# A change to a kernel

A Trainium2 kernel in raw Bass. Each change is traced through the code before it is run; then its result is given, and at the end why.

## The inputs

The reference program's inputs, by name, type and shape:

~~~text
x: float32 [64, 64, 256]
ctx_2048: float32 [64, 64, 256]
mask_BxS2_ff1: float32 [64, 64]
g_xattn: float32 [2]
g_ffn: float32 [2]
L0_xattn_Wq: float32 [64, 64]
L0_xattn_bq: float32 [64]
L0_xattn_Wk: float32 [64, 64]
L0_xattn_bk: float32 [64]
L0_xattn_Wv: float32 [64, 64]
L0_xattn_bv: float32 [64]
L0_xattn_Wo: float32 [64, 64]
L0_xattn_bo: float32 [64]
L0_ffn_router_w: float32 [256, 8]
L0_ffn_gate_proj: float32 [8, 256, 128]
L0_ffn_up_proj: float32 [8, 256, 128]
L0_ffn_down_proj: float32 [8, 128, 256]
L1_xattn_Wq: float32 [256, 256]
L1_xattn_bq: float32 [256]
L1_xattn_Wk: float32 [256, 256]
L1_xattn_bk: float32 [256]
L1_xattn_Wv: float32 [256, 256]
L1_xattn_bv: float32 [256]
L1_xattn_Wqf: float32 [64, 16]
L1_xattn_Wkf: float32 [64, 16]
L1_xattn_Wo: float32 [256, 256]
L1_xattn_bo: float32 [256]
L1_ffn_ln_w: float32 [256]
L1_ffn_ff_ln_w: float32 [256]
L1_ffn_wq: float32 [256, 2048]
L1_ffn_wk: float32 [256, 512]
L1_ffn_wv: float32 [256, 512]
L1_ffn_wo: float32 [2048, 256]
L1_ffn_wg: float32 [256, 16]
L1_ffn_w1: float32 [16, 256, 256]
L1_ffn_w3: float32 [16, 256, 256]
L1_ffn_w2: float32 [16, 256, 256]
~~~

## The kernel

This version passes the check below. Parts that the changes do not touch are left out, as marked.

~~~python
from contextlib import ExitStack
import numpy as np
import concourse.bass as bass
from concourse import mybir
fp32 = mybir.dt.float32
fp32r = mybir.dt.float32r
ALU = mybir.AluOpType
ACT = mybir.ActivationFunctionType
AX = mybir.AxisListType.X
BATCH, SEQ, DIM = 64, 64, 256
ROWS = BATCH * SEQ
PART = 128
# ... lines 13 to 23 left out
def past(eng, sem, count):
    if not (isinstance(count, int) and count <= 0):
        eng.wait_ge(sem, count)
# ... lines 27 to 42 left out
class Router:
# ... lines 44 to 126 left out
    def scale(self, act, g, row):
# ... lines 128 to 131 left out
        for i in range(self.GRP):
# ... lines 133 to 136 left out
            else:
                act.activation(self.rows[:, t, :], row(t), ACT.Copy, scale=self.rstd[:, i:i + 1]).then_inc(self.row_ready, 1)
# ... lines 139 to 145 left out
    def keep_turned(self, act, n, src, ht):
        act.wait_ge(self.t_ready, n + 1)
        past(act, self.s_ready, n // self.pieces)
        act.activation(ht, src, ACT.Copy).then_inc(self.ht_ready, 1)
# ... lines 150 to 159 left out
    def keep_scores(self, act, g, tiles, src):
# ... lines 161 to 163 left out
        act.activation(self.score[:, g * tiles:(g + 1) * tiles, 0:self.EXPERTS],
                       src.rearrange("p (t e) -> p t e", t=tiles), ACT.Copy).then_inc(self.score_out, 1)
# ... lines 166 to 189 left out
        mm = pe.matmul(ranks, self.tri[:], self.picked[:], start=True, stop=False)
# ... lines 191 to 194 left out
    def keep_ranks(self, act, src):
        act.wait_ge(self.rank_ready, 1)
        act.activation(self.kept[:], src[:, 0:self.EXPERTS * (self.n + 1)], ACT.Copy).then_inc(self.rank_out, 1)
# ... lines 198 to 237 left out
    def keep_map(self, act, src):
        act.wait_ge(self.map_ready, 1)
        act.activation(self.map_row[:], src[0:1, 0:self.blocks], ACT.Copy).then_inc(self.map_out, 1)
# ... lines 241 to 257 left out
            dve.tensor_tensor(same, self.key[:], self.top8[:, :, k:k + 1].to_broadcast([PART, n, E]), ALU.is_equal
                              ).then_inc(route, ticks.one())
            dve.wait_ge(route, ticks.n)
            dve.tensor_tensor(same, same, weight[:], ALU.mult).then_inc(route, ticks.one())
            dve.wait_ge(route, ticks.n)
            dve.tensor_reduce(self.wk[:, :, k], same, AX, ALU.add).then_inc(self.wk_ready, 1)
            dve.wait_ge(self.wk_ready, k + 1)
        dve.wait_ge(self.map_out, 1)
        dve.tensor_scalar_min(self.expert, self.map_row[:], float(E - 1)).then_inc(self.expert_ready, 1)
    def send(self, pool, first, last):
        to = self.c["moe_rows"][self.h]
        if first == 0:
            pool.wait_ge(self.idx_ready, 1)
        for n in range(first, min(last, self.n * self.TOP)):
            t, k = divmod(n, self.TOP)
            pool.indirect_dma_start(
                out=to, out_offset=bass.IndirectOffsetOnAxis(ap=self.slot[:, t, k:k + 1], axis=0),
                in_=self.rows[:, t, :], in_offset=None, bounds_check=self.blocks * PART - 1, oob_is_err=False
            ).then_inc(self.sent, 16)
    def tables(self, nc):
        made = lambda n, s, d: nc.dram_tensor(f"{self.stage}_{n}", s, d, kind="Internal").ap()
        self.out = self.c[self.stage + "_tables"] = (made("slots", (PART, self.n, self.TOP), U32),
                                                     made("weights", (PART, self.n, self.TOP), fp32),
                                                     made("block_experts", (1, self.blocks), U32))
    def leave(self, sp):
        sp.wait_ge(self.idx_ready, 1)
        sp.dma_start(self.out[0], self.slot).then_inc(self.saved, 16)
        sp.wait_ge(self.wk_ready, self.TOP)
        sp.dma_start(self.out[1], self.wk).then_inc(self.saved, 16)
        sp.wait_ge(self.expert_ready, 1)
        sp.dma_start(self.out[2], self.expert).then_inc(self.saved, 16)
    def finish(self, sp):
        sp.wait_ge(self.saved, 48)
        sp.wait_ge(self.sent, 16 * self.n * self.TOP)
CLEAR = 768
CLEARS, MORE = (16, 11), 5
def stage_softmax_attention(nc, x_in, x_out, ctx, c):
    HEADS, GROUPS, KC, T, HALF, PAIRS = 16, 4, 8, 256, 2, 8
    SPLIT = 3 * KC
    LOAD, RING, KEEP = 4, 16, 4
    ROUTED, STRETCH, SENDS = MOE_TILES["moe0"][0], 4, 4
    st = ExitStack()
    sb = lambda n, s, d=fp32: st.enter_context(nc.sbuf_tensor("soft_" + n, s, d))
    sem = lambda n: nc.alloc_semaphore("soft_" + n)
    with st:
        w_in = sb("w_in", [PART, 5, PART])
        w_out = sb("w_out", [PART, PART])
        cos_t, sin_t = sb("cos", [PART, 2 * T]), sb("sin", [PART, 2 * T])
        cols = sb("cols", [PART, 8])
        ident_f, ident = sb("ident_f", [PART, PART]), sb("ident", [PART, PART], fp32r)
        gate, shift = sb("gate", [PART, 1]), sb("shift", [PART, 1])
        half_neg = sb("half_neg", [PART, 1])
        blank = sb("blank", [PART, CLEAR // PART * DIM])
        xt, ct = sb("xt", [PART, RING, T]), sb("ct", [PART, RING, T])
        stats, mv = sb("stats", [PART, 6]), sb("mv", [PART, 2])
        var_eps, rstd, low = sb("var_eps", [PART, 1]), sb("rstd", [PART, 1]), sb("low", [PART, 1])
        xn = sb("xn", [PART, 2, T])
        by_cos, by_sin = sb("by_cos", [PART, 2 * T]), sb("by_sin", [PART, 2 * T])
        roped = sb("roped", [PART, 2 * T])
        parts = sb("parts", [PART, 2, 4, T], fp32r)
        rep = sb("rep", [PART, 4, GROUPS, 2 * T], fp32r)
        top = sb("top", [PART, 2, HALF, PART], fp32r)
        peak = sb("peak", [PART, 2, T], fp32r)
        vaug = sb("vaug", [PART, 4, HALF, HEADS, 32])
        prob = sb("prob", [PART, 4, 2, 2 * T])
        o_raw = sb("o_raw", [PART, 2, GROUPS, T])
        packed, sums = sb("packed", [PART, 2, T]), sb("sums", [PART, 2, T])
        rsum, on = sb("rsum", [PART, T]), sb("on", [PART, 2, T])
        y, xo = sb("y", [PART, 2, T]), sb("xo", [PART, KEEP, T])
# ... lines 327 to 334 stand in the diff
        last = moe_blocks(MOE_TILES["moe1"][1], 16, 4) * PART
        c["moe_ys"] = nc.dram_tensor("moe_ys", (last, DIM), fp32, kind="Internal").ap()
        blanks += [c["moe_ys"][last - (n + 1) * CLEAR:last - n * CLEAR, :] for n in range(MORE)]
        const_in, zeroed, gate_ready, shift_ready = sem("const_in"), sem("zeroed"), sem("gate"), sem("shift")
        ident_ready, rep_init, bias_mm = sem("ident"), sem("rep_init"), sem("bias_mm")
        x_in_s, c_in_s = ([sem(f"{n}{i}") for i in range(RING // LOAD)] for n in ("x", "c"))
        stats_ready, var_ready, rstd_ready, xn_ready = sem("stats"), sem("var"), sem("rstd"), sem("xn")
        low_ready = sem("low")
        qk_ready, qkrot_ready, v_ready = sem("qk"), sem("qkrot"), sem("v")
        cos_done, sin_done, roped_ready = sem("cosd"), sem("sind"), sem("roped")
        hi_ready, lo_ready, vaug_ready = sem("hi"), sem("lo"), sem("vaug")
        rep_in, peak_in = [sem(f"rep{i}") for i in range(4)], [sem(f"peak{i}") for i in range(2)]
        a_ready, a_done, peak_ready = sem("a"), sem("a_done"), sem("peak_out")
        b_ready, prob_ready, pv_done, o_out = sem("b"), sem("prob"), sem("pv"), sem("o_out")
        pack_in = [sem(f"pack{i}") for i in range(2)]
        rsum_ready, on_ready, wo_ready = sem("rsum"), sem("on"), sem("wo")
        y_ready, xo_ready = sem("y"), sem("xo")
        stored = [sem(f"stored{i}") for i in range(KEEP)]
        cleared = [sem(f"cleared{i}") for i in range(2)]
        route.tables(nc)
        NCONST = 6
        REP, PACK = 16 * 12, 16 * 8
        live = lambda n: 0 <= n < TILES
        routed = lambda n: 0 <= n < ROUTED
        RANK = ROUTED + 6
        every = range(-5, TILES + 3)
        def pair(k):
            return k // 2, (2 * (k % 2), 2 * (k % 2) + 1)
        with nc.Block() as block:
            @block.sync
            def _(sp):
                for dst, src in ((w_in, c["sa_w_in"]), (w_out, c["sa_w_out"]), (cos_t, c["sa_cos"]),
                                 (sin_t, c["sa_sin"]), (cols, c["sa_cols"]), (ident_f, c["ident"])):
                    sp.dma_start(dst[:], src).then_inc(const_in, 16)
                def load(m):
                    past(sp, xo_ready, LOAD * (m - 3))
                    past(sp, v_ready, LOAD * (m - 3))
                    at = slice(LOAD * (m % 4), LOAD * (m % 4) + LOAD)
                    for buf, src, done in ((xt, x_in, x_in_s), (ct, ctx, c_in_s)):
                        sp.dma_start(buf[:, at, :], src[LOAD * m:LOAD * (m + 1)].rearrange("t p d -> p t d")
                                     ).then_inc(done[m % 4], 16)
                load(0)
                load(1)
                route.load(sp)
                sp.wait_ge(zeroed, 6)
                for i in every:
                    if 0 <= i < len(blanks):
                        sp.dma_start(blanks[i].rearrange("(p r) d -> p (r d)", p=PART), blank[:]).then_inc(cleared[int(i >= CLEARS[0])], 16)
                    n = i + 3
                    if live(n):
                        sp.wait_ge(lo_ready, n + 1)
                        sp.wait_ge(hi_ready, n + 1)
                        sp.wait_ge(rep_init, 1)
                        past(sp, b_ready, 2 * PAIRS * (n - 3))
                        for j in range(4):
                            of = slice(32 * j, 32 * j + 32)
                            for row, which in ((0, slice(1, 4, 2)), (KC, slice(1, 3)), (2 * KC, slice(0, 4, 3))):
                                to = slice(32 * j + row, 32 * j + row + KC)
                                sp.dma_start(rep[to, n % 4, :, :].bitcast(fp32), parts[of, n % 2, which, :].bitcast(fp32)).then_inc(rep_in[n % 4], 16)
                    if live(i - 3):
                        sp.wait_ge(xo_ready, i - 2)
                        sp.dma_start(x_out[i - 3], xo[:, (i - 3) % KEEP, :]).then_inc(stored[(i - 3) % KEEP], 16)
                    if (i + 9) % LOAD == 0 and 2 <= (i + 9) // LOAD < TILES // LOAD:
                        load((i + 9) // LOAD)
                    n = i + 1
                    if live(n):
                        sp.wait_ge(peak_ready, n + 1)
                        for j in range(4):
                            at = 32 * j + SPLIT
                            sp.dma_start(rep[at:at + 1, n % 4, :, 0:T].bitcast(fp32), peak[4 * j:4 * j + 4, n % 2, :].bitcast(fp32)
# ... lines 405 to 412 left out
            def _(pool):
                pool.memset(half_neg[:], -0.5).then_inc(zeroed, 1)
                pool.memset(roped[:], 0.0).then_inc(zeroed, 1)
                pool.memset(blank[:], 0.0).then_inc(zeroed, 1)
                pool.memset(top[:].bitcast(fp32), 0.0).then_inc(zeroed, 1)
                pool.memset(vaug[:], 0.0).then_inc(zeroed, 1)
                pool.wait_ge(zeroed, 5)
                pool.memset(vaug[:, :, :, :, KC:2 * KC], 1.0).then_inc(zeroed, 1)
                pool.wait_ge(zeroed, 6)
                route.clear(pool)
                pool.wait_ge(rep_init, 1)
                for i in every:
                    t = i - 3
                    if live(t):
                        pool.wait_ge(y_ready, t + 1)
                        past(pool, stored[t % KEEP], 16 * (t // KEEP))
                        past(pool, route.row_ready, min(t - KEEP + 1, ROUTED))
                        pool.tensor_tensor(xo[:, t % KEEP, :], y[:, t % 2, :], xt[:, t % RING, :], ALU.add
                                           ).then_inc(xo_ready, 1)
                    n = i + 5
                    if live(n):
                        pool.wait_ge(var_ready, n + 1)
                        past(pool, xn_ready, n)
                        pool.tensor_tensor(rstd[:], var_eps[:], half_neg[:], ALU.pow).then_inc(rstd_ready, 1)
                    if routed(i - 4):
                        route.root(pool, i - 4)
                    t = i - 1
                    if live(t):
                        pool.wait_ge(o_out, GROUPS * (t + 1))
                        past(pool, on_ready, t - 1)
                        for j in range(4):
                            to = slice(32 * j, 32 * j + 32)
                            for row, dst in ((0, packed), (KC, sums)):
                                pool.dma_start(dst[to, t % 2, :], o_raw[32 * j + row:32 * j + row + KC, t % 2, :, :]
                                               ).then_inc(pack_in[t % 2], 16)
                    n = i + 4
                    if live(n):
                        pool.wait_ge(cos_done, 2 * (n + 1))
                        pool.wait_ge(sin_done, 2 * (n + 1))
                        past(pool, hi_ready, n)
                        past(pool, lo_ready, n)
                        pool.tensor_tensor(roped[:], by_cos[:], by_sin[:], ALU.add).then_inc(roped_ready, 1)
                        pool.wait_ge(hi_ready, n + 1)
                        pool.tensor_tensor(parts[:, n % 2, 0:4:2, :], roped[:].rearrange("p (n t) -> p n t", n=2),
                                           parts[:, n % 2, 1:4:2, :].bitcast(fp32), ALU.subtract).then_inc(lo_ready, 1)
                    if live(t):
                        pool.wait_ge(rsum_ready, t + 1)
                        past(pool, wo_ready, t - 1)
                        pool.tensor_tensor(on[:, t % 2, :], packed[:, t % 2, :], rsum[:], ALU.mult).then_inc(on_ready, 1)
                    if RANK + 1 < i < TILES:
                        if i == RANK + 2:
                            pool.wait_ge(cleared[0], 16 * CLEARS[0])
                        route.send(pool, SENDS * (i - RANK - 2), SENDS * (i - RANK - 1))
                route.send(pool, SENDS * (TILES - RANK - 2), 2 * ROUTED)
            @block.scalar
            def _(act):
                act.wait_ge(const_in, 16 * NCONST)
                act.wait_ge(zeroed, 6)
                act.activation(gate[:], cols[:, 6:7], ACT.Tanh).then_inc(gate_ready, 1)
                act.activation(rep[:].rearrange("p s g t -> p (s g) t"),
                               roped[:].unsqueeze(1).to_broadcast([PART, 4 * GROUPS, 2 * T]),
                               ACT.Identity, bias=cols[:, 5:6]).then_inc(rep_init, 1)
                def exp(i, k):
                    for h in range(2 if live(i) else 0):
                        act.wait_ge(b_ready, 2 * (PAIRS * i + k) + h + 1)
                        past(act, pv_done, GROUPS * i + k // 2 - 1)
                        act.activation(prob[:, k % 4, h, :], p_b[:, 2 * T * h:2 * T * (h + 1)], ACT.Exp).then_inc(prob_ready, 1)
                def keep(t, g):
                    if live(t):
# ... lines 482 to 488 stand in the diff
                    exp(i, 1)
                    exp(i, 2)
                    keep(i - 1, 3)
                    exp(i, 3)
                    if routed(i - 6):
                        route.keep_scores(act, i - 6, 1, p_x[0][:, T:T + 8])
                    exp(i, 4)
                    keep(i, 0)
                    exp(i, 5)
                    n = i + 5
                    if live(n):
                        act.wait_ge(low_ready, n + 1)
                        past(act, qkrot_ready, n - 1)
                        act.activation(xn[:, n % 2, :], xt[:, n % RING, :], ACT.Identity, bias=low[:], scale=rstd[:]
                                       ).then_inc(xn_ready, 1)
                    n = i + 1
                    if live(n) or live(i + 3):
                        act.wait_ge(v_ready, i + 4)
                    if live(n):
                        past(act, peak_in[n % 2], 64 * (n // 2))
                        act.activation(peak[0:HEADS, n % 2, :], p_x[0][0:HEADS, T:2 * T], ACT.Copy).then_inc(peak_ready, 1)
                    n = i + 3
                    if live(n):
                        past(act, pv_done, GROUPS * (n - 3))
                        act.activation(vaug[:, n % 4, :, :, 0:KC].rearrange("p c h k -> p (c h) k"),
                                       p_x[0][:, 0:T].rearrange("p (n k) -> p n k", k=KC), ACT.Copy).then_inc(vaug_ready, 1)
                    exp(i, 6)
                    keep(i, 1)
                    exp(i, 7)
                    if routed(i - 4):
                        route.scale(act, i - 4, lambda t: xo[:, t % KEEP, :])
                    if routed(i - 5):
                        route.keep_turned(act, i - 5, p_x[0][:, 0:T], turned[:])
                    if i == RANK:
                        route.keep_ranks(act, p_x[0])
                        route.exps(act, ROUTED // STRETCH)
                    if i == RANK + 1:
                        route.keep_map(act, p_x[0])
                    n = i + 4
                    if live(n):
                        act.wait_ge(roped_ready, n + 1)
                        past(act, rep_in[n % 4 - 2], REP * ((n - 2) // 4 + 1) if n >= 2 else 0)
                        act.activation(parts[:, n % 2, 1:4:2, :], roped[:].rearrange("p (n t) -> p n t", n=2), ACT.Copy
                                       ).then_inc(hi_ready, 1)
                    t = i - 2
                    if live(t):
                        act.wait_ge(wo_ready, t + 1)
                        if t == 0:
                            act.wait_ge(shift_ready, 1)
                        past(act, xo_ready, t - 1)
                        act.activation(y[:, t % 2, :], p_x[1][:, 0:T], ACT.Identity, bias=shift[:], scale=gate[:]
                                       ).then_inc(y_ready, 1)
            @block.vector
            def _(dve):
                dve.wait_ge(const_in, 16 * NCONST)
                dve.wait_ge(zeroed, 6)
                dve.tensor_copy(ident[:], ident_f[:]).then_inc(ident_ready, 1)
                route.prepare(dve)
                dve.wait_ge(gate_ready, 1)
                dve.wait_ge(bias_mm, 1)
                dve.tensor_scalar(shift[:], p_x[0][:, 7:8], cols[:, 4:5], gate[:], ALU.add, ALU.mult
                                  ).then_inc(shift_ready, 1)
                def rope(n, rotated):
                    if not live(n):
                        return
                    table, out, done = (sin_t, by_sin, sin_done) if rotated else (cos_t, by_cos, cos_done)
                    dve.wait_ge(qkrot_ready if rotated else qk_ready, n + 1)
                    past(dve, roped_ready, n)
                    for s in range(2):
                        b = 2 * s + int(rotated)
                        dve.scalar_tensor_tensor(out=out[:, s * T:(s + 1) * T], in0=p_x[1][:, s * T:(s + 1) * T],
                                                 scalar=cols[:, b:b + 1], in1=table[:, s * T:(s + 1) * T],
                                                 op0=ALU.add, op1=ALU.mult).then_inc(done, 1)
                def maxima(i, at):
                    n, k = (i + 1, at + 4) if at < 4 else (i + 2, at - 4)
                    if not live(n):
# ... lines 565 to 575 stand in the diff
                    maxima(i, 0)
                    if live(new):
                        dve.wait_ge(x_in_s[new // LOAD % 4], 16 * (new // RING + 1))
                        dve.bn_stats(stats[:], xt[:, new % RING, :]).then_inc(stats_ready, 1)
                        dve.wait_ge(stats_ready, 2 * new + 1)
                        dve.bn_aggr(mv[:], stats[:]).then_inc(stats_ready, 1)
                        dve.wait_ge(stats_ready, 2 * new + 2)
                        past(dve, rstd_ready, new)
                        dve.tensor_scalar_add(var_eps[:], mv[:, 1:2], EPS).then_inc(var_ready, 1)
                    if routed(i - 4):
                        dve.wait_ge(xo_ready, i - 3)
                        route.spread(dve, i - 4, lambda t: xo[:, t % KEEP, :])
                    maxima(i, 1)
                    rope(i + 4, False)
                    maxima(i, 2)
                    maxima(i, 3)
                    rope(i + 4, True)
                    maxima(i, 4)
                    if live(new):
                        dve.wait_ge(rstd_ready, new + 1)
                        dve.scalar_tensor_tensor(out=low[:], in0=mv[:, 0:1], scalar=-1.0, in1=rstd[:],
                                                 op0=ALU.mult, op1=ALU.mult).then_inc(low_ready, 1)
                    maxima(i, 5)
                    maxima(i, 6)
                    if routed(i - 4):
                        route.centre(dve, i - 4)
                    maxima(i, 7)
                    if routed(i - 6) and (i - 5) % STRETCH == 0:
                        route.choose(dve, i - 5 - STRETCH, STRETCH, i - 5)
                    if i == RANK - 1:
                        route.tally(dve)
                    if i == RANK + 1:
                        route.place(dve)
                    if i == RANK + 3:
                        route.weigh(dve)
                    t = i - 1
                    if live(t):
                        dve.wait_ge(pack_in[t % 2], PACK * (t // 2 + 1))
                        past(dve, on_ready, t)
                        dve.reciprocal(rsum[:], sums[:, t % 2, :]).then_inc(rsum_ready, 1)
            @block.tensor
            def _(pe):
                pe.wait_ge(const_in, 16 * NCONST)
                pe.matmul(p_x[0][:, 0:8], w_out[:], cols[:], start=True, stop=True).then_inc(bias_mm, 1)
                pe.wait_ge(ident_ready, 1)
                pe.wait_ge(shift_ready, 1)
                def both(i, k):
                    n, m = (i + 1, k + 4) if k < 4 else (i + 2, k - 4)
                    if live(i) and k == 0:
                        pe.wait_ge(peak_in[i % 2], 64 * (i // 2 + 1))
                    if live(n) and m == 0:
                        pe.wait_ge(rep_in[n % 4], REP * (n // 4 + 1))
                    for h in range(2):
# ... lines 629 to 635 stand in the diff
                                g, rows = pair(k)
                                of, at = slice(32 * rows[h], 32 * rows[h] + SPLIT + 1), T + c * PART
                                mm = pe.matmul(p_b[:, out], rep[of, i % 4, g, at:at + PART], rep[of, i % 4, g, 0:T],
                                               start=True, stop=True)
                                if c == HALF - 1:
                                    mm.then_inc(b_ready, 1)
# ... lines 642 to 648 stand in the diff
                def values(i, g):
                    if not live(i):
# ... lines 651 to 660 stand in the diff
                def project(n, rotated):
                    if not live(n):
                        return
                    r = int(rotated)
                    if rotated:
                        pe.wait_ge(cos_done, 2 * (n + 1))
                    else:
                        pe.wait_ge(xn_ready, n + 1)
                        pe.wait_ge(c_in_s[n // LOAD % 4], 16 * (n // RING + 1))
                        past(pe, sin_done, 2 * n)
                        past(pe, y_ready, n - 6)
                    pe.matmul(p_x[1][:, 0:T], w_in[:, r, :], xn[:, n % 2, :], start=True, stop=True)
                    pe.matmul(p_x[1][:, T:2 * T], w_in[:, 2 + r, :], ct[:, n % RING, :], start=True, stop=True
                              ).then_inc(qkrot_ready if rotated else qk_ready, 1)
                for i in every:
                    both(i, 0)
                    project(i + 4, False)
                    both(i, 1)
                    values(i - 1, 3)
                    if routed(i - 6):
                        route.grade(pe, i - 6, 1, p_x[0][:, T:T + 8], turned)
                    both(i, 2)
                    project(i + 4, True)
                    both(i, 3)
                    values(i, 0)
                    both(i, 4)
                    n, v = i + 1, i + 3
                    past(pe, vaug_ready, min(v, TILES))
                    past(pe, peak_ready, min(n, TILES))
                    past(pe, route.score_out, min(i - 5, ROUTED))
                    past(pe, route.ht_ready, min(i - 5, ROUTED))
                    if i > RANK:
                        pe.wait_ge(route.rank_out, 1)
                    if i > RANK + 1:
                        pe.wait_ge(route.map_out, 1)
                    mm = None
                    if live(n):
                        pe.wait_ge(a_done, 2 * PAIRS * (n + 1))
                        for tc in range(HALF):
                            mm = pe.matmul(p_x[0][:, T + tc * PART:T + (tc + 1) * PART], top[:, n % 2, tc, :], ident[:],
                                           start=True, stop=True)
                    if live(v):
                        for sc in range(HALF):
                            mm = pe.matmul(p_x[0][:, sc * PART:(sc + 1) * PART],
                                           ct[:, v % RING, sc * PART:(sc + 1) * PART], w_in[:, 4, :], start=True, stop=True)
                    if mm is not None:
                        mm.then_inc(v_ready, 1)
                    both(i, 5)
                    values(i, 1)
                    both(i, 6)
                    t = i - 2
                    if live(t):
                        pe.wait_ge(on_ready, t + 1)
                        past(pe, sin_done, 2 * min(i + 5, TILES))
                        past(pe, y_ready, t)
                        pe.matmul(p_x[1][:, 0:T], w_out[:], on[:, t % 2, :], start=True, stop=True).then_inc(wo_ready, 1)
                    both(i, 7)
                    if routed(i - 5) or i in (RANK, RANK + 1):
                        past(pe, vaug_ready, min(i + 4, TILES))
                        past(pe, peak_ready, min(i + 2, TILES))
                    if routed(i - 5):
                        route.turn(pe, i - 5, 1, p_x[0], ident_f[:])
                    if i == RANK:
                        route.rank(pe, p_x[0])
                    if i == RANK + 1:
                        route.map_blocks(pe, p_x[0], ident_f)
                    values(i, 2)
def _rows():
    r = np.arange(128)
    return (4 * (r % 4) + r // 32) * 8 + r // 4 % 8
def _tables():
# ... lines 732 to 737 left out
    of = _rows() % 8
    return {"sa_cos": np.concatenate([cos8[of] * s, cos8[of]], 1).astype(f),
            "sa_sin": np.concatenate([sin8[of] * s, sin8[of]], 1).astype(f)}
# ... lines 741 to 751 left out
    for r, at in enumerate(rows):
# ... lines 753 to 762 left out
CHUNK = 512
CHUNKS = ROWS // CHUNK
def stage_experts(nc, name, x_in, x_out, w_gate, w_up, w_down, c, EXPERTS, HIDDEN, TOP, norm, skip=None):
    KC = DIM // PART
# ... lines 767 to 774 left out
    NEW = COUNT[1]
    GRP = 4
    GROUPS = NEW // GRP
# ... lines 778 to 789 left out
    with st:
        def sb(n, s, d=fp32, of=st):
            return of.enter_context(nc.sbuf_tensor(f"{name}_{n}", s, d))
# ... lines 793 to 797 left out
        at = sb("at", [PART, 2, MC, PART])
        with ExitStack() as early:
            raw = sb("raw", [PART, RAWS, KC, W2], of=early)
        with ExitStack() as early:
            x_new, ht = sb("x_new", [PART, NEW, DIM], of=early), sb("ht", [PART, GRP * DIM], of=early)
# ... lines 803 to 815 left out
        bank = lambda n: st.enter_context(nc.psum_tensor(f"{name}_{n}", [PART, CHUNK], fp32))
        p_t, p_gu, p_at, p_y = ([bank(f"{n}{i}") for i in range(2)] for n in ("pt", "pgu", "pat", "py"))
        const_in, gate_ready, table_in = sem("const_in"), sem("gate"), sem("table")
        x_in_s = [sem(f"x{g}") for g in range(GROUPS)]
# ... lines 820 to 832 left out
        behind = lambda b, first: next((g for g in range(GROUPS) if b == first + 3 * g), None)
        MEASURE, SCALE, TURN, GRADE, CHOOSE = (EXPERTS - 1 + i for i in (0, 1, 2, 4, 5))
        RANK = CHOOSE + 3 * GROUPS
# ... lines 836 to 839 left out
        with nc.Block() as block:
            @block.sync
            def _(sp):
# ... lines 843 to 864 left out
                for b in range(-3, ALL):
# ... lines 866 to 871 left out
                    if b + 3 == EXPERTS:
                        sp.wait_ge(wlo_ready, EXPERTS)
                        for g in range(GROUPS):
# ... lines 875 to 899 left out
            def _(pool):
                route.clear(pool)
                for g in range(GROUPS):
# ... lines 903 to 932 left out
            def _(act):
# ... lines 934 to 941 left out
                def high(e):
                    act.wait_ge(raw_in[e % RAWS], 32 * (e // RAWS + 1))
                    if norm == "layer":
                        act.activation(w_hi[:, e, :, :], raw[:, e % RAWS, :, :], ACT.Copy).then_inc(whi_ready, KC)
                    else:
                        for k in range(KC):
                            act.activation(w_hi[:, e, k, :], raw[:, e % RAWS, k, :], ACT.Copy, scale=route.norm_w[:, k:k + 1]
                                           ).then_inc(whi_ready, 1)
                def routing(b):
# ... lines 951 to 960 left out
                    if b == RANK:
                        route.keep_ranks(act, p_y[b % 2])
                        route.exps(act, GROUPS)
                    if b == MAP:
                        route.keep_map(act, p_y[b % 2])
                for b in range(-2, ALL + 2):
                    if b + 2 < EXPERTS:
                        high(b + 2)
                    if b + 2 < ALL:
                        act.wait_ge(xt_mm, b + 3)
                        past(act, gu_mm, b + 1)
                        act.activation(xt_hi[:, b % 2, :, :], p_t[b % 2][:, 0:DIM].rearrange("p (k t) -> p k t", k=KC),
                                       ACT.Copy).then_inc(xhi_ready, 1)
# ... lines 974 to 978 left out
                    if 0 <= b < ALL:
                        act.wait_ge(at_mm, b + 1)
                        past(act, y_mm, b - 1)
                        act.activation(at[:, b % 2, :, :], p_at[b % 2][:, 0:HIDDEN].rearrange("p (m t) -> p m t", m=MC),
                                       ACT.Copy).then_inc(at_ready, 1)
# ... lines 984 to 991 left out
            def _(dve):
# ... lines 993 to 1003 left out
                def routing(b):
# ... lines 1005 to 1011 left out
                    if g is not None:
                        route.choose(dve, GRP * g, GRP, g + 1)
                        if g == GROUPS - 1:
# ... lines 1015 to 1070 left out
            def _(pe):
                pe.wait_ge(const_in, 32)
                pe.wait_ge(table_in, 48)
                def routing(b):
                    bank = p_y[b % 2]
                    for i in range(2):
                        g = behind(b, TURN + i)
                        if g is not None:
                            past(pe, y_ready, b - 1)
                            route.turn(pe, GRP * g + 2 * i, 2, bank, ident[:])
                    g = behind(b, GRADE)
                    if g is not None:
                        past(pe, y_ready, b - 1)
                        route.grade(pe, g, GRP, bank, ht)
                    if b == RANK:
                        past(pe, y_ready, b - 1)
                        route.rank(pe, bank)
                    if b == MAP:
                        past(pe, y_ready, b - 1)
                        route.map_blocks(pe, bank, ident)
# ... lines 1091 to 1167 left out
def stage_linear_attention(nc, x_in, x_out, ctx, c):
    KC, TPC, HEADS, HC, F = 2, CHUNK // PART, 16, 16, 64
    PAIRS, HALF = HEADS // 2, 4
# ... lines 1171 to 1175 left out
    with st:
# ... lines 1177 to 1190 left out
        qf = sb("qf", [PART, 2, PAIRS, CHUNK])
        kf = sb("kf", [PART, 2, HEADS * F])
        vb = sb("vb", [PART, 2, PAIRS, 2, 2, E])
        kv = sb("kv", [PART, 2, PAIRS, 2, 2, E])
        den, rden = sb("den", [PART, HALF, 2]), sb("rden", [PART, HALF, 2])
        on, o_t = sb("on", [PART, 2, DIM]), sb("o_t", [PART, 2, DIM])
        xr, y, xo = sb("xr", [PART, 2, DIM]), sb("y", [PART, DIM]), sb("xo", [PART, 2, DIM])
        bank = lambda n: st.enter_context(nc.psum_tensor(f"la_{n}", [PART, CHUNK], fp32))
        p_t, p_k, p_v, p_kv, p_q, p_y = (bank(n) for n in ("ptt", "pk", "pv", "pkv", "pq", "py"))
        p_p = [bank(f"pp{i}") for i in range(2)]
# ... lines 1201 to 1228 left out
        TRANSPOSE, QK, QF = (1, TPC, 1), (5, 4, 2), (0, PAIRS, 2)
        with nc.Block() as block:
# ... lines 1231 to 1276 left out
            def _(act):
                act.wait_ge(const_in, 16 * 7)
                act.activation(w_hi[:], raw, ACT.Copy).then_inc(whi_ready, 1)
                act.activation(gate[:], cols[:, 4:5], ACT.Tanh).then_inc(gate_ready, 1)
                def chunk_step(ch):
                    new = ch.plus(1)
                    for t in range(TPC):
                        r = Row(ch, t - 1)
                        for half in range(2):
                            if r.live:
# ... lines 1287 to 1289 left out
                                act.activation(kv[0:F, r.slot, HALF * half:HALF * half + HALF, :, 0, :],
                                               p_kv[0:F, 0:HALF * 2 * E].rearrange("p (a b e) -> p a b e", a=HALF, b=2),
                                               ACT.Copy).then_inc(kv_low, 1)
                            for m in due(t, half, *TRANSPOSE) if live(new) else ():
                                act.wait_ge(t_ready, TPC * new.n + m + 1)
                                act.activation(t_hi[:, new.slot, :, :, m * PART:(m + 1) * PART],
                                               p_t[:].rearrange("p (x k t) -> p x k t", x=2, k=KC), ACT.Copy
# ... lines 1297 to 1301 left out
                            for m in due(t, half, *QF) if live(ch) else ():
                                act.wait_ge(qf_mm, PAIRS * ch.n + m + 1)
                                act.activation(qf[:, ch.slot, m, :], p_p[m % 2][:], ACT.Relu).then_inc(qf_ready, 1)
                        r = Row(ch, t - 3)
                        if r.live:
                            act.wait_ge(ot_mm, r.n + 1)
                            past(act, y_mm, r.n - 1)
                            act.activation(o_t[:, r.slot, :], p_y[:, 0:DIM], ACT.Copy).then_inc(ot_ready, 1)
                program(act, chunk_step)
            @block.vector
            def _(dve):
# ... lines 1313 to 1332 left out
                def chunk_step(ch):
                    new = ch.plus(1)
                    for t in range(TPC):
                        now, r1, r2, r4 = Row(ch, t), Row(ch, t - 1), Row(ch, t - 2), Row(ch, t - 4)
                        for half in range(2):
# ... lines 1338 to 1342 left out
                            if r1.live:
# ... lines 1344 to 1346 left out
                                dve.tensor_copy(kv[F:PART, r1.slot, HALF * half:HALF * half + HALF, :, 1, :],
                                                p_kv[F:PART, 0:HALF * 2 * E].rearrange("p (a b e) -> p a b e", a=HALF, b=2)
                                                ).then_inc(kv_high, 1)
                            if now.live and half == 0:
                                dve.wait_ge(v_mm, now.n + 1)
                                for b in range(2):
                                    p = slice(64 * b, 64 * b + 64)
                                    dve.tensor_tensor(vb[p, now.slot, :, :, b, 0:HC],
                                                      p_v[p, 0:DIM].rearrange("p (a h e) -> p a h e", a=PAIRS, h=2),
                                                      bv[p].rearrange("p (a h e) -> p a h e", a=PAIRS, h=2), ALU.add
# ... lines 1357 to 1381 left out
                            if r2.live:
# ... lines 1383 to 1386 left out
                                sums = p_q[:, 0:HALF * 2 * E].rearrange("p (a h e) -> p a h e", a=HALF, h=2)
# ... lines 1388 to 1391 left out
                                dve.tensor_tensor(on[:, r2.slot, half * PART:(half + 1) * PART].rearrange("p (a h e) -> p a h e", a=HALF, h=2),
                                                  sums[:, :, :, 0:HC], rden[:].unsqueeze(3).to_broadcast([PART, HALF, 2, HC]),
# ... lines 1394 to 1396 left out
            def _(pe):
# ... lines 1398 to 1412 left out
                def chunk_step(ch):
                    new = ch.plus(1)
                    for t in range(TPC):
                        now, r1, r2, r3, r4 = (Row(ch, t - d) for d in range(5))
                        for half in range(2):
# ... lines 1418 to 1425 left out
                            if r1.live:
# ... lines 1427 to 1431 left out
                                for a in range(HALF):
                                    pair = HALF * half + a
# ... lines 1434 to 1457 left out
                            for m in due(t, half, *QF) if live(ch) else ():
                                if m >= 2:
                                    pe.wait_ge(qf_ready, PAIRS * ch.n + m - 1)
                                at = WFQ + (m % HALF) * PART
                                products(p_p[m % 2][:], [(w_hi[:, at:at + PART], w_lo[:, at:at + PART],
                                                          qk_hi[:, ch.slot, m // HALF, :],
                                                          qk_lo[:, ch.slot, m // HALF, :])]).then_inc(qf_mm, 1)
                            for m in due(t, half, *QK) if live(new) else ():
                                if m == 0:
                                    pe.wait_ge(tlo_ready, TPC * (new.n + 1))
                                if m < 2:
                                    past(pe, qf_ready, PAIRS * new.n)
# ... lines 1470 to 1479 left out
                            if r2.live:
                                if half == 0 and r2.t == 0:
                                    pe.wait_ge(qf_ready, PAIRS * (r2.ch.n + 1))
# ... lines 1483 to 1485 left out
                                for a in range(HALF):
                                    pair = HALF * half + a
# ... lines 1488 to 1523 left out
QHEADS, KVHEADS, HD, RQ = 32, 8, 64, 4
def stage_causal_attention(nc, x_in, z_out, c):
    KC, PAIRS, TPC, M5 = 2, 4, CHUNK // PART, RQ + 1
# ... lines 1527 to 1530 left out
    UNITS = CHUNKS * PAIRS
    STEPS = 2 * UNITS
    SPC = 2 * PAIRS
# ... lines 1534 to 1536 left out
    with st:
# ... lines 1538 to 1556 left out
        bank = lambda n, w=1: st.enter_context(nc.psum_tensor(f"ca_{n}", [PART, w * CHUNK], fp32))
        p_s, p_p, p_t = bank("ps", 2), bank("pp"), bank("p_t")
        p_o, p_y = [bank(f"po{i}") for i in range(2)], [bank(f"py{i}") for i in range(2)]
# ... lines 1560 to 1613 left out
        with nc.Block() as block:
# ... lines 1615 to 1695 left out
            def _(act):
                act.wait_ge(const_in, 16 * NCONST)
                for n in range(PIECES):
                    cuts = scaled(n)
                    for i, (lo, hi, k) in enumerate(cuts):
                        op = act.activation(w_hi[:, n * PIECE + lo:n * PIECE + hi], raw[:, n * PIECE + lo:n * PIECE + hi], ACT.Copy,
# ... lines 1702 to 1704 left out
                def fetch(u, m):
# ... lines 1706 to 1709 left out
                    act.activation(q_f[:, p % 2, :], p_p[:], ACT.Copy).then_inc(qf_ready, 1)
                def turned(n, t):
                    if live(n):
                        act.wait_ge(pt_mm, 2 * n + t + 1)
                        past(act, pv_ready, n)
                        act.activation(pt[:, t, :], p_t[:], ACT.Copy).then_inc(pt_ready, 1)
                for n in steps:
# ... lines 1717 to 1729 left out
                    if j < 2 and 0 <= ch < CHUNKS:
                        for t in (2 * j, 2 * j + 1):
# ... lines 1732 to 1735 left out
                            act.activation(v[:, t, :], p_p[:], ACT.Copy).then_inc(v_ready, 1)
                    new = fresh(n, 4)
                    if new is not None:
                        for h, turned_rows in enumerate((p_t, p_p)):
                            act.wait_ge(t_ready, 2 * new + h + 1)
                            act.activation(ht_hi[:, :, 2 * h * PART:(2 * h + 2) * PART],
                                           turned_rows[:].rearrange("p (k t) -> p k t", k=KC), ACT.Copy).then_inc(hthi_ready, 1)
                    if live(n - 1):
                        for rho in range(2):
                            act.wait_ge(pv_ready, n)
                            past(act, y_ready, n - 1)
                            act.activation(ot_hi[:, rho:RQ:2, :].rearrange("p r (t q) -> p r t q", t=2),
                                           p_o[rho][:].rearrange("p (t r q) -> p r t q", t=2, r=2), ACT.Copy
                                           ).then_inc(othi_ready, 1)
                    new = fresh(n, 3)
                    if new is not None:
# ... lines 1752 to 1754 left out
                        for t in range(TPC):
                            act.activation(hn[:, t, :], z[:, new % ZB, t, :], ACT.Copy, scale=rstd[:, t:t + 1]
# ... lines 1757 to 1773 left out
            def _(dve):
# ... lines 1775 to 1829 left out
                for n in steps:
# ... lines 1831 to 1896 left out
                    if live(n - 1):
                        for rho in range(2):
                            dve.wait_ge(othi_ready, 2 * (n - 1) + rho + 1)
                            at = ot_hi[:, rho:RQ:2, :].rearrange("p r (t q) -> p r t q", t=2)
                            dve.tensor_tensor(ot_lo[:, rho:RQ:2, :].rearrange("p r (t q) -> p r t q", t=2),
                                              p_o[rho][:].rearrange("p (t r q) -> p r t q", t=2, r=2), at.bitcast(fp32),
                                              ALU.subtract).then_inc(otlo_ready, 1)
            @block.tensor
            def _(pe):
# ... lines 1906 to 1912 left out
                def project(u, m):
                    p = M5 * u + m
                    ch, kp = u // PAIRS, u % PAIRS
# ... lines 1916 to 1932 left out
                def project_values(ch, t):
                    if t % 2 == 0:
                        pe.wait_ge(qf_ready, M5 * (PAIRS * ch + 2) + (0, 3)[t // 2])
# ... lines 1936 to 1981 left out
                def values(n):
# ... lines 1983 to 1985 left out
                    ch, kp = u // PAIRS, u % PAIRS
# ... lines 1987 to 1991 left out
                    for t in range(2):
                        for b in range(2):
                            for rho in range(2):
                                for s in range(2):
                                    rows, at = slice(HD * rho, HD * rho + HD), (2 * kp + s) * HD
                                    quarter = lambda a: a.rearrange("p (t r b q) -> p t r b q", t=2, r=2, b=2)
                                    mm = pe.matmul(quarter(p_o[rho][HD * s:HD * s + HD, :])[:, t, :, b, :],
# ... lines 1999 to 2002 left out
                def project_out(n, t):
# ... lines 2004 to 2006 left out
                    ch, kp = u // PAIRS, u % PAIRS
# ... lines 2008 to 2012 left out
                    mm = products(p_y[h][:, t * DIM:(t + 1) * DIM],
# ... lines 2014 to 2016 left out
                                  start=(kp == 0 and t == 0), stop=(kp == PAIRS - 1 and t == 1))
                    if t == 1:
                        mm.then_inc(y_ready, 1)
                for n in steps:
# ... lines 2021 to 2040 left out
                    if new is not None:
                        pe.wait_ge(hn_ready, TPC * (new + 1))
                        past(pe, pt_ready, 2 * n)
                        past(pe, qf_ready, M5 * PAIRS * new)
# ... lines 2045 to 2053 left out
                    if r is not None:
                        past(pe, pt_ready, 2 * n)
                        pe.wait_ge(qf_ready, M5 * (PAIRS * (r + 2) + 1))
# ... lines 2057 to 2119 left out
~~~

## The check

Each version is built for the chip and then run in the instruction-level simulator with its race detector on. The run must end, and the outputs must be finite and agree with the reference within bounds. A version can fail by a data race, a semaphore race, a deadlock, NaN or inf, wrong values, a read of memory that it has not written, or a refusal by the build. The simulator fills memory that was never written with NaN and refuses most reads of bytes that still belong to an earlier tile.

## Change 1, to the kernel above

~~~diff
--- before.py
+++ after.py
@@ -327,8 +327,9 @@
         turned = sb("turned", [PART, T])
         route = Router(nc, st, "soft", "moe0", 0, c, 8, 2, "layer", 1)
         ps = lambda n, w: st.enter_context(nc.psum_tensor("soft_" + n, [PART, w], fp32))
-        p_a, p_b = ps("pa", 4 * T), ps("pb", 4 * T)
-        p_o, p_x = ([ps(f"{n}{i}", 2 * T) for i in range(2)] for n in ("po", "px"))
+        p_a, p_b = ps("pa", 6 * T), ps("pb", 4 * T)
+        p_o = ps("po", 2 * T)
+        p_x = [ps(f"px{i}", 2 * T) for i in range(2)]
         moe_rows = c["moe_rows"] = [nc.dram_tensor(f"moe_rows{h}", (n * CLEAR, DIM), fp32, kind="Internal").ap()
                                     for h, n in enumerate(CLEARS)]
         blanks = [rows[n * CLEAR:(n + 1) * CLEAR, :] for rows, count in zip(moe_rows, CLEARS) for n in range(count)]
@@ -482,7 +483,7 @@
                         act.wait_ge(pv_done, GROUPS * t + g + 1)
                         if g == 0:
                             past(act, pack_in[t % 2], PACK * (t // 2))
-                        act.activation(o_raw[:, t % 2, g, :], p_o[g % 2][:, 0:T], ACT.Copy).then_inc(o_out, 1)
+                        act.activation(o_raw[:, t % 2, g, :], p_o[:, 0:T], ACT.Copy).then_inc(o_out, 1)
                 for i in every:
                     exp(i, 0)
                     keep(i - 1, 2)
@@ -565,11 +566,12 @@
                         return
                     g, rows = pair(k ^ 1)
                     for h, j in enumerate(rows):
+                        bank = (2 * (PAIRS * n + k) + h) % 3
                         dve.wait_ge(a_ready, 2 * (PAIRS * n + k) + h + 1)
                         if k == h == 0:
                             past(dve, peak_ready, n - 1)
                         heads = top[:, n % 2, :, 0:HEADS].rearrange("p c (j g) -> p j c g", g=GROUPS)
-                        dve.tensor_reduce(heads[:, j, :, g], p_a[:, 2 * T * h:2 * T * (h + 1)].rearrange("p (c s) -> p c s", c=HALF),
+                        dve.tensor_reduce(heads[:, j, :, g], p_a[:, 2 * T * bank:2 * T * (bank + 1)].rearrange("p (c s) -> p c s", c=HALF),
                                           AX, ALU.max).then_inc(a_done, 1)
                 for i in every:
                     new = i + 5
@@ -629,7 +631,7 @@
                         if live(i):
                             past(pe, prob_ready, 2 * (PAIRS * i + k) + h - 1)
                         if live(n):
-                            past(pe, a_done, 2 * (PAIRS * n + m) + h - 1)
+                            past(pe, a_done, 2 * (PAIRS * n + m) + h - 2)
                         for c in range(HALF):
                             out = slice((2 * h + c) * T, (2 * h + c + 1) * T)
                             if live(i):
@@ -642,7 +644,8 @@
                             if live(n):
                                 g, rows = pair(m ^ 1)
                                 of, at = slice(32 * rows[h], 32 * rows[h] + SPLIT), c * PART
-                                mm = pe.matmul(p_a[:, out], rep[of, n % 4, g, at:at + PART], rep[of, n % 4, g, T:2 * T],
+                                bank = (2 * (PAIRS * n + m) + h) % 3
+                                mm = pe.matmul(p_a[:, (2 * bank + c) * T:(2 * bank + c + 1) * T], rep[of, n % 4, g, at:at + PART], rep[of, n % 4, g, T:2 * T],
                                                start=True, stop=True)
                                 if c == HALF - 1:
                                     mm.then_inc(a_ready, 1)
@@ -651,10 +654,10 @@
                         return
                     pe.wait_ge(prob_ready, 2 * (PAIRS * i + 2 * g + 2))
                     pe.wait_ge(vaug_ready, i + 1)
-                    past(pe, o_out, GROUPS * i + g - 1)
+                    past(pe, o_out, GROUPS * i + g)
                     for sc in range(HALF):
                         for j in range(4):
-                            mm = pe.matmul(p_o[g % 2][32 * j:32 * j + 32, 0:T], vaug[:, i % 4, sc, 4 * g + j, :],
+                            mm = pe.matmul(p_o[32 * j:32 * j + 32, 0:T], vaug[:, i % 4, sc, 4 * g + j, :],
                                            prob[:, (2 * g + j // 2) % 4, j % 2, sc * T:(sc + 1) * T],
                                            start=(sc == 0), stop=(sc == HALF - 1), tile_position=(0, 32 * j))
                     mm.then_inc(pv_done, 1)
~~~

### Trace

1. The hunks in order.
 - Hunk 1: PSUM tensors. `p_a` goes from `4 * T` to `6 * T` columns, `p_b` stays, `p_o` changes from a list of two to one tensor of `2 * T`, and `p_x` stays a list of two.
 - Hunk 2: ACT `keep` reads `p_o[:, 0:T]` instead of `p_o[g % 2]`. Semaphores are `pv_done` and `o_out`.
 - Hunk 3: DVE `maxima` reads `p_a` at a bank counted modulo 3. Semaphores are `a_ready` and `a_done`.
 - Hunk 4: the PE wait on `a_done` is lowered by one.
 - Hunk 5: the PE score matmul writes `p_a` at the bank counted modulo 3.
 - Hunk 6: PE `values` writes the single `p_o`, and its wait on `o_out` is raised by one.

2. PSUM space. With `T` = 256 in fp32, `p_a` is 6·256·4 = 6144 B, or 3 banks; `p_b` is 4096 B, or 2 banks; `p_o` is 2048 B, or 1; `p_x` is 2·2048 B, or 2. The sum is 16384 B, 8 banks, which is exactly the 16 KiB per partition. Before, it was 2+2+2+2 = 8, so the total has not moved. The router receives `p_x` views in this stage (`route.grade(pe, i - 6, 1, p_x[0][:, T:T + 8], turned)`), so no further bank is visible. Every tensor is a whole number of banks, so slices stay bank-aligned whatever the order. It fits.

3. Stale names. Does any printed line still index `p_o` as a list in this stage? The two users are `keep` and `values`, and both are edited. The `p_o[rho]` lines belong to `stage_causal_attention`, which has its own. `p_a` is used only in `maxima` and `both`, and both are edited. `out` is still defined and still used by the `p_b` matmul. `bank` is local in each function. Closed.

4. Bank formula on both sides. Let U = 2·(8n + k) + h. DVE uses `(2 * (PAIRS * n + k) + h) % 3`; PE uses the same with `m`. The mapping of (i, k) to (n, m) is identical: `(i + 1, k + 4) if k < 4 else (i + 2, k - 4)`.
 - First trips: i = -2, k = 4 gives n = 0, m = 0, so U = 0, 1 use banks 0, 1; k = 5 gives U = 2, 3 in banks 2, 0.
 - Tile boundary: n = 0, m = 7, h = 1 is U = 15, bank 0; n = 1, m = 0 is U = 16, bank 1. Sixteen is not a multiple of 3, but the count is global, so the ring continues without a jump.
 - Columns: PE writes `(2 * bank + c) * T` for c = 0, 1, which is 512·bank to 512·bank + 511; DVE reads `2 * T * bank` to `2 * T * (bank + 1)`. The spans are equal, each exactly one 2 KiB bank, and the rearrange by `c` is unchanged.

 Both also use `pair(... ^ 1)` on the same number, so the row group agrees.

5. Is the relaxed `a_done` wait one too low? PE writing U overwrites the result of U-3. DVE reduces in order of U, and each reduce does `.then_inc(a_done, 1)`, so reduce U-3 is finished at `a_done` = U-2. The wait is `2 * (PAIRS * n + m) + h - 2` = U-2.
 - U = 0, 1, 2 give -2, -1, 0, skipped by `past`; banks 0, 1, 2 are fresh.
 - U = 3 (bank 0) waits 1, meaning reduce 0 is done.
 - U = 16 (bank 1) waits 14: reduce 13 is done, and 13 % 3 = 1.
 - The last, U = 16·TILES - 1, waits for reduce U-3 in the same manner.

 The increment sits on the reduce itself, so it marks completion. DVE still waits `a_ready` ≥ U+1, raised by the c = 1 matmul of U; the Trainium skill's TensorE page has matmuls completing in program order, so c = 0 is covered. Closed with exact equality.

6. Could PE's extra lead break something else that leaned on the tighter wait? `top` is read by PE only after `pe.wait_ge(a_done, 2 * PAIRS * (n + 1))`, which is unchanged. DVE rewrites `top` slot n % 2 after `past(dve, peak_ready, n - 1)`, also unchanged. `rep` slot n % 4 is refilled only after `past(sp, b_ready, 2 * PAIRS * (n - 3))`; the a-matmuls of tile n-4 come before its b-matmuls in PE order, so `b_ready` covers them. Nothing else waits on a count derived from the old lead.

7. Row tiles in one bank. The b matmul at k uses rows `pair(k)` and the a matmul `pair(m ^ 1)`, so they can run in different row tiles at once. They write `p_b` and `p_a`, different banks. Consecutive a-matmuls U and U+1 from different row tiles land in different banks of the ring. U and U+3 share a bank but are separated by reduce U. PE writes and DVE reads in the same bank are likewise separated by step 5, which the PSUM page demands bank by bank.

8. Single `p_o`. Let V = 4i + g. PE `values` writes after `past(pe, o_out, GROUPS * i + g)`, that is V copies finished, including copy V-1, the last reader of this bank. V = 0 skips, V = 1 waits 1, V = 7 waits 7. ACT copy V waits `pv_done` ≥ V+1, raised by the last matmul of V. The four j outputs are in separate quadrants, each opening with `start=(sc == 0)` and adding at sc = 1, so no open group is cleared by another. Written and read spans are both columns 0:T on all 128 partitions. No race.

9. Does the stricter `o_out` wait close a cycle? PE order: both 0, both 1, values(i-1,3), both 2, both 3, values(i,0), both 4, transposes, both 5, values(i,1), both 6, both 7, values(i,2). ACT order: exp 0, keep(i-1,2), exp 1, exp 2, keep(i-1,3), exp 3, exp 4, keep(i,0), exp 5, xn/peak/vaug, exp 6, keep(i,1), exp 7.
 - values(i-1,3) needs keep(i-1,2). That needs exp 0, fed by both 0, and `pv_done` 4i-1 from the previous iteration. All precede.
 - values(i,0) needs keep(i-1,3). Before it, exp 2 needs both 2 and `past(act, pv_done, GROUPS * i + k // 2 - 1)` = 4i, which is values(i-1,3), already issued on PE.
 - values(i,1) needs keep(i,0). Before it exp 4 needs both 4 and `pv_done` 4i+1 from values(i,0). Both are earlier on PE.
 - values(i,2) needs keep(i,1). Before it exp 6 needs both 6 and `pv_done` 4i+2 from values(i,1); both are earlier, and both 7 already required exp 6 (`prob_ready` 16i+14).

 No wait points forward.

10. keep(i,0) also waits `PACK * (t // 2)` on `pack_in`: the packing of tile i-2. Can that now depend on values(i,1)? Pool packs i-2 in its iteration i-1 after `o_out` ≥ 4(i-1). What comes before it there is y of tile i-4 and `var_ready` for n = i+4, with the tail of Pool's iteration i-2, all fed by PE work of iteration i-1 or earlier. No dependency reaches values(i,1) of iteration i.

 The ACT work between exp 5 and exp 6 (`low_ready`, `v_ready`) needs PE only up to the transposes before both 5; both 7 already depended on it. At the drain, i = TILES runs values(TILES-1,3) after keep(TILES-1,2), with dead exps skipped. No deadlock.

11. Operand legality. The matmul output is one bank, fp32; DVE has one PSUM input; the ACT copy reads PSUM into SBUF. No GpSimd or DMA operand in PSUM was added.

12. Weighing. The riskiest new access is the PE overwrite of `p_a` bank U % 3 with the lowered wait; `h - 2` together with one `a_done` increment per reduce closes it exactly. The single `p_o` is closed by `past(pe, o_out, GROUPS * i + g)`, and its program orders leave no cycle. The forecast is that the version passes.

Verdict before the run: it passes the check (chance of passing: 95 in 100).

### Result

The version passed the check. It also gave the right result on a Trainium2 chip.

## Why change 1 passed

A near version failed with a data race:

~~~text
PsumBankConflict: PSUM bank conflict (core 0): PE WRITE(soft_po) and the earlier Activation READ(soft_po) both use PSUM bank 5, partitions 0-31, and nothing orders them: the earlier instruction is Activation instruction #26 and engine PE is only synchronized with Activation instructions through #25.
Prior Instruction I-1935 : ACT Activation wait:S[soft_pv]>=1 out=[dt.float32@soft_o_raw_set:[[2048, 128], [1, 256]]] in=[dt.float32@soft_po_set:[[512, 128], [1, 256]], 0, 1, 0] func=ActivationFunctionType.Copy  update:S[soft_o_out]++1
[cut]
~~~

From that version to this one:

~~~diff
--- before.py
+++ after.py
@@ -329,6 +329,5 @@
         ps = lambda n, w: st.enter_context(nc.psum_tensor("soft_" + n, [PART, w], fp32))
         p_a, p_b = ps("pa", 6 * T), ps("pb", 4 * T)
-        p_both = ps("po", 2 * T)
-        p_o = [p_both[:, 0:T], p_both[:, T:2 * T]]
+        p_o = ps("po", 2 * T)
         p_x = [ps(f"px{i}", 2 * T) for i in range(2)]
         moe_rows = c["moe_rows"] = [nc.dram_tensor(f"moe_rows{h}", (n * CLEAR, DIM), fp32, kind="Internal").ap()
@@ -485,5 +484,5 @@
                         if g == 0:
                             past(act, pack_in[t % 2], PACK * (t // 2))
-                        act.activation(o_raw[:, t % 2, g, :], p_o[g % 2], ACT.Copy).then_inc(o_out, 1)
+                        act.activation(o_raw[:, t % 2, g, :], p_o[:, 0:T], ACT.Copy).then_inc(o_out, 1)
                 for i in every:
                     exp(i, 0)
@@ -656,8 +655,8 @@
                     pe.wait_ge(prob_ready, 2 * (PAIRS * i + 2 * g + 2))
                     pe.wait_ge(vaug_ready, i + 1)
-                    past(pe, o_out, GROUPS * i + g - 1)
+                    past(pe, o_out, GROUPS * i + g)
                     for sc in range(HALF):
                         for j in range(4):
-                            mm = pe.matmul(p_o[g % 2][32 * j:32 * j + 32, :], vaug[:, i % 4, sc, 4 * g + j, :],
+                            mm = pe.matmul(p_o[32 * j:32 * j + 32, 0:T], vaug[:, i % 4, sc, 4 * g + j, :],
                                            prob[:, (2 * g + j // 2) % 4, j % 2, sc * T:(sc + 1) * T],
                                            start=(sc == 0), stop=(sc == HALF - 1), tile_position=(0, 32 * j))
~~~

It holds because the wait on `o_out` grew together with the loss of a bank. `p_a` now takes 3 banks and `p_b` 2, so `p_o` has a single one. With V = 4i + g, `past(pe, o_out, GROUPS * i + g)` makes PE wait for V finished copies, so ACT has read V-1 before PE writes V.

The near version also put both buffers in one bank, as column halves of `p_both`, but kept `past(pe, o_out, GROUPS * i + g - 1)`. That orders PE only against copy V-2, the last reader of the same columns. Its message gives bank 5, which fits banks 0 to 4 for `p_a` and `p_b`. I-1935 waits `soft_pv` >= 1, so it is copy 0. The PE write is not named; it is likely values(0,1), whose wait was `o_out` 0 and was skipped. PE was synchronized through #25, likely the second half of `exp(0, 4)`, since `both(0, 5)` waits `prob_ready` 10 and the copy comes next on ACT.

The deciding rule is in the message and on the Trainium skill's PSUM page: two engines collide per bank and quadrant, even at disjoint columns. The `p_a` ring holds likewise: U waits `a_done` U-2, which includes reduce U-3.

The trace in hindsight. The forecast was right. Step 8 decided it for `p_o`: V = 1 waits 1, V = 7 waits 7, where the near version waited 0 and 6. Step 5 closed the `p_a` ring: U = 3 waits 1, U = 16 waits 14. Step 12 ranked the `p_a` overwrite as riskiest, while the near version broke at `p_o`; both were closed by the right lines. Steps 9 and 10 leave the routing calls out of their orders, such as `route.grade` on PE and `route.root` on Pool, whose bodies are not printed; that these close no cycle is shown by the run, which ended. The chip run also gave the right result for this version. The near version on a chip: not run.

To carry over. When two PSUM buffers are merged into one bank, even as disjoint column halves, recount the writer's wait so that it covers the last read of the whole bank. When one gains a bank, check that the relaxed wait still covers the reader exactly one ring length back.
